# A change to a kernel

A Trainium2 kernel in Tile for eight cores. Each change is traced through the code before it is run; then its result is given, and at the end why.

## The inputs

From the reference program:

~~~python
kernel_name = 'mk_flamingo_gated_d1_seqx_r4_8085e8'
~~~

The reference program's inputs, by name, type and shape, before any split over the cores:

~~~text
x: bfloat16 [32, 100, 512]
ctx_1024: bfloat16 [32, 361, 256]
g_xattn: bfloat16 [1]
g_ffn: bfloat16 [1]
L0_xattn_Wq: bfloat16 [512, 2048]
L0_xattn_Wk: bfloat16 [256, 2048]
L0_xattn_Wv: bfloat16 [256, 2048]
L0_xattn_Wo: bfloat16 [2048, 512]
L0_xattn_gq: bfloat16 [128]
L0_xattn_gk: bfloat16 [128]
L0_ffn_w_gate: bfloat16 [2048, 512]
L0_ffn_w_up: bfloat16 [2048, 512]
L0_ffn_w_down: bfloat16 [512, 2048]
~~~

## The kernel

This version passes the check below.

~~~python
import math
import concourse.bass as bass
import concourse.tile as tile
from concourse import mybir
from concourse.masks import make_identity
F32 = mybir.dt.float32
BF16 = mybir.dt.bfloat16
ACT = mybir.ActivationFunctionType
ALU = mybir.AluOpType
AX = mybir.AxisListType
ALL = ("core_a", "core_b", "hbm")
GROUPS = [list(range(8))]
MAGIC = 12582912.0
SHIFT, BOUND = 50.0, 120.0
NB, S, SKV, DIM, CD, H, D, FF = 4, 100, 361, 512, 256, 16, 128, 2048
CH = [(0, 128), (128, 128), (256, 105)]
NBUF = {"k": 2, "s": 2, "a": 2, "m": 1, "w": 1}
ORDER = """
l0 l0 fw l0 c0 c0:v k0.3 k0.3:a k0.3:g k0.2 k0.2:a l0 l0 gn l0:v k0.1 k0.1:v k0.1:g k0.0 gn gn gn k0.0:a q0 q0:a
k0.2:a k1.2 k1.2:v th k1.1 k1.1:v q0:a th k1.0 j0 j0 k1.0:a j0 k1.3 q1 n0.1 th k1.1:v gn gn k1.3:v j0 j0 th q1:a q1:a
k2.0 th k2.0:v n0.2 k0.0:g n0.0 n0.3 k1.3:v i0 i0 k1.0:g k2.0:g k2.2 k2.2:v s0.2 j1 j1 q2 n1.1 n1.0 s0.0 q2:v k1.2:v
k2.1 j1 s0.2 j1 s0.0 k2.3 n1.3 n1.2 k2.1:a l1 l2 k2.1:v k2.2:g s0.1 k3.0 k2.3:a l1 i1 l1 k3.0:a k2.3:g s0.1 n2.2 s0.3
s0.3 d0:g k3.1 k3.1:a k3.1:g d0:g k3.2 n2.1 n2.3 n2.0 q3 j1 l1 q2:v l1 j2 c1 k3.3 l3 q3:a j2 i2 j2 k3.2:a i1 l1:v c1:v
s1.0 j2 k3.3:v s1.0 k4.1 k4.1:a s1.2 q4 s1.2 j2 b0 k3.0:g k4.3 s1.1 n3.1 s1.3 l2 q4:a wa q3:v wa j3 s1.1 k4.3:a k3.3:g
n3.3 k4.2 p0 k3.2:g n3.2 c2 k4.0 n3.0 s1.3 i2 p0:a j3 q4:g i3 k4.3:g k4.1:g wa k4.2:a b0 c2:v wa wa r0 wa r0:v s2.2 j4
p1 k5.3 s2.1 n4.3 o0 n4.1 wa k4.2:g k4.0:a s2.2 j3 p1:v k5.3:v o0 r1 r1:v wb d1:v k4.0:g d1:g s2.0 k5.1 l2 s2.1 k5.0
j3 l2 j3 wb wb q5 s2.3 k5.1:a s2.0 k5.0:a j4 q5:a k6.0 q6 b1 n4.0 i3 s2.3 k6.0:a l3 j4 q6:a s3.0 n4.2 i4 k5.2 wo0.0
k5.1:g n5.1 s3.2 k5.2:a s3.0 k5.0:g k5.3:g j4 n5.3 k6.1 s3.1 k6.3 n5.0 b1 j4 i4 s3.2 k6.1:a s3.1 d2:g k5.2:g d2:g q5:a
o1 l2 p2 p2:a o1 k6.3:a l2:a q6:g s3.3 q7 k6.2 q7:a s3.3 r2 s4.1 wc0 wc1 wc0 wc2 wc1 wc2 k7.0 r2:a k6.2:a k7.0:a s4.1
n5.2 k6.1:g k6.2:g d3:v b2 s4.0 j5 wo0.1 d3:g i5 s4.0 k7.1 q7:g k6.0:g k7.0:g k6.3:g j5 k7.1:a k7.1:g b2 wc3 r3 wc0
s4.3 k7.2 wc0:a j5 r3:a i5 s4.3 k8.0 j6 s4.2 o2 s4.2 k7.2:v p3 o2 k7.3 j5 wc1 j6 p3:a wc2 wc1:a wc2:a k7.3:a k8.0:v j5
q8 b3 wc4 wc3 q8:a b3 c3 n6.2 c3:a n6.1 n6.3 s5.2 s5.2 wo0.2 s5.0 k8.1 n6.0 wc3 s5.0 l3 o3 s5.1 j6 i6 k8.0:a s5.1 r4
k7.3:a r4:a wc3:v q8:g k8.2 s5.3 o3 wc5 wc4 k8.1:v wc5 k7.2:g d4:g d4:g p4 wc4 n7.0 j7 j6 k8.3 n7.1 n7.2 i6 s5.3 p4:a
k8.3:a k8.2:a wc4:v j6 n7.3 wc5 wc5:v wd fp r5 r5:a s6.0 b4 s6.2 wo0.3 k9.1 s6.0 j7 j7 i7 k9.1:a wt0:a i7 s6.2 d5:g q9
j8 k9.0 k9.0:a k9.3 s6.1 n8.0 s6.1 k9.3:a b4 k8.2:g k8.3:g k9.0:g k8.1:g q9:v l3 j7 j7 o4 s6.3 k9.2 s6.3 o4 n8.2 p5
d5:v n8.3 s7.2 b5 k9.2:v s7.0 k10.0 j8 s7.2 p5:v b5 wo1.0 n8.1 s7.3 q9:g d6:g k9.1:g s7.0 k10.0:a k9.3:a k10.1 k10.1:a
i8 d6:g q10 s7.3 wt0 j9 n9.1 p6 k9.2:v q10:a n9.2 ln0 ln0 s7.1 i8 j8 j8 p6:a s7.1 k10.3 k10.3:a d7:g q11 j8 r6 l3 s8.1
q10:g ln0 ln0 ln0 ln0 ln0 ln0 ln0 ln0 j9 q11:a r6:a l3:a o5 o5 b6 s8.1 n9.0 k10.2 s8.3 k11.2 k10.2:a ln0 k11.2:a s8.3
s8.0 n9.3 i9 k10.1:g r7 k11.0 wo1.1 k12.0 s8.2 k11.0:a r7:a k12.0:a i9 j9 s8.0 b6 ln0 k10.0:v k10.3:g k10.2:g q11:g
d7:g n10.1 o6 o6 k11.1 j9 j10 k11.3 j9 xq0 s8.2 k11.3:v k11.1:v p7 xq0:a j10 p7:a b7 s9.3 s9.3 n10.0 s9.1 k12.2 n10.3
s9.1 k12.2:a g0.0 s9.0 wo1.2 o7 g0.0 j10 g0.0 g0.0 s9.0 s9.2 n10.2 g0.6 i10 s9.2 k11.2:g d8:v b7 o7 wo1.3 j11 r8
k11.1:v j11 g0.6 j11 g0.6 g0.0 k11.0:v k12.0:a wt1:v g0.0 r8:a g0.6 j10 wt1 ln1 j10 ln1 g0.6 ln1 i10 g0.1 n11.0 g0.1
g0.1 g0.1 g0.1 g0.4 g0.4 g0.6 p8 ln1 g0.4 p8:a ln1 g0.4 q12 q12:a g0.1 g0.1 g0.4 ln1 g0.4 k12.3 d8:g k12.3:a p9 p9:a
b8 s10.3 s10.3 g0.3 g0.3 b8 g0.2 g0.3 g0.2 k13.0 q13 s10.0 n11.1 o8 s10.1 n11.2 k13.0:v g0.3 g0.2 g0.2 q13:a g0.2
s10.0 o8 g0.2 r9 s10.1 q12:g d9:g k11.3:g n11.3 i11 j11 s10.2 r9:a s10.2 k13.2 n12.0 k12.1 k12.1:a ln1 g0.3 d9:g j11
ln1 q13:g k12.3:g ln1 g0.3 g0.3 q14 s11.3 p10 i11 q14:a k13.2:a s11.3 p10:a b9 s11.2 j12 j12 j12 k13.1 k13.1:a g0.5
g0.5 s11.2 d10:g k12.1:g k12.2:g k13.2:g d10:g k13.0:g n12.2 n12.3 o9 k14.0 k13.3 k14.0:a s11.1 s11.0 b9 ln1 o9 j12
k14.1 r10 k13.3:a s11.1 s11.0 k13.1:g d11:g q14:g d11:g j12 g0.6 g0.3 b10 g0.7 s12.2 s12.0 n12.1 r10:a k14.1:a g0.5
b10 i12 g0.7 k13.3:a g0.5 i12 g0.7 g0.5 g0.5 g0.7 g0.7 ln1 k15.1 r11 n13.2 j13 n13.0 n13.1 p11 n13.3 r11:v g0.7 ln1
wo2.0 b11 k14.3 k15.1:a p11:a i13 j13 s12.2 k14.3:a s12.0 wo2.1 k14.2 xq1 k14.2:a xq1:a k15.3 s12.1 o10 s12.1 j13
k15.3:a b11 g1.6 g1.6 g1.6 o11 o10 g0.5 g0.7 o11 g0.7 g0.5 s12.3 wo2.2 j13 wo2.3 k14.2:g k14.1:g k14.3:g k14.0:a g1.6
i13 s12.3 wt2:a j14 g1.6 g0.7 h0 j13 g1.6 h0 g1.6 h0 k15.0 wt2 k15.2 ln2 hb0 x0.0 ln2 hb0 ln2 x0.0 x0.2 k15.0:a j14
k15.2:a g1.1 g1.1 g1.1 g1.1 g1.1 ln2 g1.0 g1.0 j14 g1.2 g1.2 q15 r12 g1.0 g1.2 g1.0 q15:a g1.2 ln2 r12:a x0.1 g1.1 ln2
x0.2 g1.0 x0.3 g1.2 g1.0 ln2 g1.2 ln2 g1.3 g1.3 g1.3 g1.3 g1.3 n14.2 n14.1 n14.3 s13.3 j14 n14.0 s13.3 i14 s13.0 ln2
g1.3 j14 g1.3 x0.3 p12 g1.1 x0.1 ln2 p12:v d12:g q15:g g1.7 s13.0 s13.1 g1.7 s13.1 i14 y0.0 s13.2 g1.4 s13.2 j15
k15.0:g d12:g s14.2 b12 n15.0 y0.1 k15.3:g n15.3 s14.0 y0.2 g1.7 ln2 g1.4 g1.7 s14.2 j15 s14.0 g1.4 j15 b12 ln2 y0.3
yt0:a s14.1 o12 o12 s14.3 j15 s14.1 g1.4 s14.3 g1.5 g1.5 g1.3 g1.7 p13 yt0 g1.4 j15 g1.7 g1.4 ob0 p13:a g1.5 g1.5 g1.5
g1.7 g1.5 k15.2:g d13:g d13:g k15.1:g xq2 r13 r13:a xq2:a n15.1 n15.2 p14 p14:a b13 s15.1 d14:g se0 d14:g g2.7 s15.0
g2.2 r14 i15 g2.7 i15 s15.0 g2.7 r14:a s15.1 b13 g1.5 b14 s15.3 s15.2 s15.3 g2.2 s15.2 g2.2 d15:g d15:g g2.2 g2.7
wo3.0 o13 g1.7 g1.5 b14 o14 g1.7 o13 o14 h1 h1 g2.7 g2.2 g2.7 g2.2 h1 p15 r15 p15:a b15 g2.6 r15:a g2.6 g2.6 o15 hb1
wo3.1 g2.1 b15 wo3.2 g2.6 g2.6 x1.1 o15 wo3.3 x1.2 g2.6 g2.1 g2.1 g2.1 g2.1 x1.1 g2.1 g2.3 g2.3 ln3 ln3 ln3 g2.3 g2.0
g2.0 g2.3 ln3 ln3 ln3 g2.3 ln3 g2.3 ln3 g2.0 g2.0 g2.0 ln3 g2.0 ln3 ln3 ok x1.0 ok x1.0 g2.1 x1.2 ln3 x1.3 x1.3 g2.5
g2.4 g2.4 g2.5 g2.5 g2.5 g2.3 hb1 g2.6 g2.5 g2.5 g2.4 g2.4 g2.4 g2.4 y1.0 y1.1 y1.2 y1.3 yt1:a ok xq3 yt1 ob1 se1
xq3:a g3.0 st g3.0 g2.3 g2.5 g2.7 g2.5 g2.7 g2.7 g3.6 g3.0 g3.6 h2 g3.4 g3.6 h2 h2 hb2 hb2 x2.1 x2.0 x2.1 x2.0 g3.3
g3.2 x2.3 x2.3 x2.2 g3.3 x2.2 g3.4 g3.2 g3.2 g3.4 g3.3 g3.3 g3.6 y2.0 y2.1 y2.2 y2.3 yt2:a g0.1 g3.2 g2.0 g3.4 g3.1
yt2 ob2 se2 g3.1 g3.1 g3.1 g3.3 g3.5 g3.7 g3.5 g3.5 g3.5 g3.5 h3 g3.7 g3.7 g3.7 h3 h3 h3 hb3 x3.0 x3.0 x3.1 x3.1 x3.2
x3.2 x3.3 x3.3 hb3 y3.0256 y3.1256 y3.2256 y3.3256 ob3.256 se3.256 y3.00 g0.4 g3.0 g1.2 g2.1 g0.0 g2.4 g3.1 g0.2 g1.1
ok y3.10 y3.20 g1.0 g2.2 ok g1.4 y3.30 ob3.0 se3.0 ok
"""
def input_shard_spec():
    return {
        "x": (ALL, None, None),
        "ctx_1024": (ALL, None, None),
        "L0_ffn_w_gate": (ALL, None),
        "L0_ffn_w_up": (ALL, None),
        "L0_ffn_w_down": (None, ALL),
    }
def kernel(tc: tile.TileContext, ins: dict, outs: list) -> None:
    nc = tc.nc
    V, A, P, T, SY = nc.vector, nc.scalar, nc.gpsimd, nc.tensor, nc.sync
    x, ctx = ins["x"], ins["ctx_1024"]
    out = outs[0]
    with tc.sbuf_pool(name="pp", bufs=1) as pp, tc.psum_pool(name="psum", bufs=1) as ps:
        wpool = tc.sbuf_pool(name="wp", bufs=1)
        wp = wpool.__enter__()
        def bank(tag, shape, dt=F32):
            return ps.tile(shape, dt, tag=tag, name="ps_" + tag, bufs=NBUF[tag])
        A.preload_act_table_set("natural_log_exp_and_others")
        x_sb = pp.tile([S, NB, DIM], BF16, name="x_sb")
        wo = pp.tile([128, H, DIM], BF16, name="wo")
        gat = pp.tile([128, 8, 3072], BF16, name="gat")
        loc = wp.tile([128, 3072], BF16, name="loc")
        wq = pp.tile([128, 4, H * D], BF16, name="wq")
        wk = pp.tile([128, 2, H * D], BF16, name="wk")
        wv = pp.tile([128, 2, H * D], BF16, name="wv")
        ctxn = pp.tile([128, NB, 3, CD], BF16, name="ctxn")
        ctxTs = {}
        xnT = pp.tile([128, 4, NB, S], BF16, name="xnT")
        g2 = pp.tile([128, 2], BF16, name="g2")
        gs = pp.tile([128, 1], F32, name="gs")
        gg = pp.tile([128, 2], BF16, name="gg")
        tgx = pp.tile([128, 2], F32, name="tgx")
        ws = pp.tile([128, 3], F32, name="ws")
        idq = pp.tile([S, S], F32, name="idq")
        fl = pp.tile([128, 2], F32, name="fl")
        soc = pp.tile([128, 2], F32, name="soc")
        cst = pp.tile([128, 4], F32, name="cst")
        wgn = wp.tile([128, 2, DIM], BF16, name="wgn")
        wun = wp.tile([128, 2, DIM], BF16, name="wun")
        wdn = wp.tile([128, 4, 256], BF16, name="wdn")
        dens = pp.tile([S, NB, 16], BF16, name="dens")
        gsf = pp.tile([128, 1], F32, name="gsf")
        gb = pp.tile([128, 1], F32, name="gb")
        bad = pp.tile([128, 1], F32, name="bad")
        okc = pp.tile([S, 8, 1], F32, name="okc")
        flag = pp.tile([1, 1], mybir.dt.int32, name="flag")
        mcx = pp.tile([S, NB], F32, name="mcx")
        x1 = pp.tile([S, NB, DIM], F32, name="x1")
        identf = pp.tile([128, 128], F32, name="identf")
        identb = pp.tile([128, 128], BF16, name="identb")
        make_identity(nc, identb[:])
        V.tensor_copy(identf[:], identb[:])
        wqv = ins["L0_xattn_Wq"][:, :].rearrange("(c p) n -> p c n", p=128)
        wkv = ins["L0_xattn_Wk"][:, :].rearrange("(c p) n -> p c n", p=128)
        wvv = ins["L0_xattn_Wv"][:, :].rearrange("(c p) n -> p c n", p=128)
        def ld_ctx(b, e):
            e.dma_start(out=ctxn[:, b, 0:2, :], in_=ctx[b, 0:256, :].rearrange("(j p) c -> p j c", p=128))
            e.dma_start(out=ctxn[0:105, b, 2, :], in_=ctx[b, 256:361, :])
        def ld_w(t, v, g):
            SY.dma_start(out=t[:, :, g * 512:(g + 1) * 512], in_=v[:, :, g * 512:(g + 1) * 512])
        ld_ctx(0, SY)
        A.dma_start(out=x_sb[:, 0, :], in_=x[0, :, :])
        ld_w(wk, wkv, 0)
        ld_w(wq, wqv, 0)
        A.dma_start(out=g2[:, 0:1], in_=ins["L0_xattn_gq"][:].rearrange("(p o) -> p o", o=1))
        A.dma_start(out=g2[:, 1:2], in_=ins["L0_xattn_gk"][:].rearrange("(p o) -> p o", o=1))
        ld_w(wk, wkv, 1)
        ld_w(wq, wqv, 1)
        ld_w(wv, wvv, 0)
        ld_w(wk, wkv, 2)
        ld_w(wq, wqv, 2)
        ld_w(wv, wvv, 1)
        SY.dma_start(out=x_sb[:, 1:4, :], in_=x[1:4, :, :].rearrange("b s d -> s b d"))
        ld_w(wk, wkv, 3)
        ld_w(wq, wqv, 3)
        ld_w(wv, wvv, 2)
        ld_ctx(1, SY)
        ld_w(wv, wvv, 3)
        SY.dma_start(out=wgn[:], in_=ins["L0_ffn_w_gate"][:, :].rearrange("(j p) c -> p j c", p=128))
        SY.dma_start(out=wun[:], in_=ins["L0_ffn_w_up"][:, :].rearrange("(j p) c -> p j c", p=128))
        SY.dma_start(out=wdn[:], in_=ins["L0_ffn_w_down"][:, :].rearrange("(j p) c -> p j c", p=128))
        for b in range(2, NB):
            ld_ctx(b, SY)
        A.dma_start(out=gg[:, 0:1], in_=ins["g_xattn"][:].rearrange("(p o) -> p o", p=1).broadcast_to([128, 1]))
        A.dma_start(out=gg[:, 1:2], in_=ins["g_ffn"][:].rearrange("(p o) -> p o", p=1).broadcast_to([128, 1]))
        wov = ins["L0_xattn_Wo"][:, :].rearrange("(h p) n -> p h n", p=128)
        SY.dma_start(out=wo[:, 0:6, :], in_=wov[:, 0:6, :])
        zero = wp.tile([128, 384], BF16, name="zero")
        V.memset(zero[:], 0.0)
        onesb = pp.tile([128, 1], BF16, name="onesb")
        V.memset(onesb[:], 1.0)
        onesf = pp.tile([128, 128], F32, name="onesf")
        V.memset(onesf[:], 1.0 / (FF * DIM))
        V.tensor_scalar(idq[:], identf[:S, :S], 127.0, None, op0=ALU.mult)
        magic = pp.tile([128, 1], F32, name="magic")
        V.memset(magic[:], MAGIC)
        kqs = []
        for i in range(6):
            t = pp.tile([128, 384], BF16, name=f"kq{i}")
            V.memset(t[:, SKV:384], 0.0)
            kqs.append(t)
        def warm(n, cols=384):
            pd = bank("w", [128, 384])
            for _ in range(n):
                T.matmul(pd[:, :cols], zero[:, 0:128], zero[:, :cols], start=True, stop=True)
        pick = [""]
        def cp(dst, src, e, scale=None):
            e = pick[0] or e
            if e == "a":
                A.activation(dst, src, ACT.Copy, scale=1.0 if scale is None else scale)
            elif scale is not None:
                V.tensor_scalar(dst, src, scale, None, op0=ALU.mult)
            else:
                V.tensor_copy(dst, src)
        def sq(dst, src, e):
            e = pick[0] or e
            if e == "a":
                A.activation(dst, src, ACT.Square)
            else:
                (P if e == "g" else V).tensor_tensor(dst, src, src, op=ALU.mult)
        def ln1(b):
            st = pp.tile([S, 6], F32, name="st", bufs=2)
            mv = pp.tile([S, 2], F32, name="mv", bufs=2)
            V.bn_stats(st[:], x_sb[:, b, :])
            V.bn_aggr(mv[:], st[:])
            yield
            rs = pp.tile([S, 1], F32, name="rs", bufs=2)
            A.activation(rs[:], mv[:, 1:2], ACT.Ln, bias=1e-5)
            yield
            A.activation(rs[:], rs[:], ACT.Exp, scale=-0.5)
            yield
            xn = pp.tile([S, DIM], BF16, name="xn", bufs=1)
            V.tensor_scalar(xn[:], x_sb[:, b, :], mv[:, 0:1], rs[:], op0=ALU.subtract, op1=ALU.mult)
            yield
            pt = bank("s", [128, 4, S], BF16)
            for c in range(4):
                T.transpose(pt[:, c, :], xn[:, c * 128:(c + 1) * 128], identb[:S, :S])
            yield
            cp(xnT[:, :, b, :], pt[:], "a")
        def ctx_t(b):
            pt = bank("s", [128, 2, 384], BF16)
            for c in range(2):
                for (o, n) in CH:
                    T.transpose(pt[:, c, o:o + n], ctxn[:n, b, o // 128, c * 128:(c + 1) * 128], identb[:n, :n])
            yield
            ctxTs[b] = pp.tile([128, 2, 384], BF16, name="ctxT", bufs=2)
            cp(ctxTs[b][:, :, 0:SKV], pt[:, :, 0:SKV], "v" if b else "a")
        def bcast(dst, col, n=S):
            T.matmul(dst, col.broadcast_to([n, 128]), identb[:n, :n], start=True, stop=True)
        part = pp.tile([128, 3, 2], F32, name="part")
        parts = pp.tile([128, 8, 6], F32, name="parts")
        thr = pp.tile([128, 6], F32, name="thr")
        def wabs():
            for i, w in enumerate((wgn, wun, wdn)):
                for hf in range(2):
                    jk = wp.tile([128, 512], BF16, name="jk", bufs=1)
                    src = w[:].rearrange("p a b -> p (a b)")[:, hf * 512:(hf + 1) * 512]
                    if hf == 0:
                        A.activation(jk[:], src, ACT.Abs, accum_out=part[:, i, hf:hf + 1])
                    else:
                        V.tensor_reduce(part[:, i, hf:hf + 1], src, axis=AX.X, op=ALU.add, apply_absolute_value=True)
                    yield
            with tc.collective(replica_groups=GROUPS, shared_outs=[parts[:]], sems=1) as cc:
                (recv,) = cc.sems
                inc = cc.remote_dma_broadcast_einops(parts[:], part[:].rearrange("p f h -> p (f h)"), remote_sem=recv, repeat="R p f -> S p R f")
                cc.wait_inc(recv, inc, acquire=[parts[:]])
            P.memset(wo[0:1, 6, 0:1], 0.0)
            SY.dma_start(out=wo[:, 6:16, :], in_=wov[:, 6:16, :])
        def wquant():
            tot = pp.tile([128, 3], F32, name="tot")
            V.tensor_reduce(tot[:], parts[:].rearrange("p r (f h) -> p f r h", h=2), axis=AX.XY, op=ALU.add)
            yield
            pm = bank("w", [128, 3])
            T.matmul(pm[:], onesf[:], tot[:], start=True, stop=True)
            yield
            V.tensor_scalar(ws[:], pm[:], 1e-5, None, op0=ALU.max)
            V.tensor_scalar(thr[:, 0:3], ws[:], 0.5, None, op0=ALU.mult)
            V.tensor_scalar(thr[:, 3:6], ws[:], -0.5, None, op0=ALU.mult)
            V.tensor_scalar(cst[:, 0:1], ws[:, 0:1], 0.15, -1.0, op0=ALU.min, op1=ALU.mult)
            V.scalar_tensor_tensor(bad[:], ws[:, 0:1], 0.15, bad[:], op0=ALU.is_gt, op1=ALU.max)
            V.tensor_tensor(cst[:, 1:2], ws[:, 0:1], ws[:, 1:2], op=ALU.mult)
            V.tensor_scalar(cst[:, 2:3], ws[:, 2:3], 1.0 / 127.0, None, op0=ALU.mult)
            V.tensor_copy(fl[:, 0:1], cst[:, 1:2])
            V.tensor_copy(fl[:, 1:2], ws[:, 1:2])
            V.tensor_scalar(soc[:], fl[:], cst[:, 2:3], tgx[:, 1:2], op0=ALU.mult, op1=ALU.mult)
            V.reciprocal(fl[:], fl[:])
            V.tensor_scalar(fl[:], fl[:], 1e-5, None, op0=ALU.mult)
        def wquant_v(i, half):
            w = (wgn, wun, wdn)[i]
            if i < 2:
                src = w[:, half, :].rearrange("p (d e) -> p d e", d=4)
            else:
                src = w[:, :, half * 128:(half + 1) * 128]
            lo = wp.tile([128, 4, 128], BF16, name="lo", bufs=2)
            V.tensor_scalar(lo[:], src, thr[:, 3 + i:4 + i], None, op0=ALU.is_lt)
            yield
            wt = wp.tile([128, 4, 128], BF16, name="wt", bufs=3)
            V.scalar_tensor_tensor(wt[:], src, thr[:, i:i + 1], lo[:], op0=ALU.is_gt, op1=ALU.subtract)
            yield
            pt = bank("s", [128, 4, 128], BF16)
            for d in range(4):
                T.transpose(pt[:, d, :], wt[:, d, :], identb[:])
            yield
            if i < 2:
                dst = loc[:, i * 1024:(i + 1) * 1024].rearrange("p (d e) -> p d e", d=4)[:, :, half * 128:(half + 1) * 128]
            else:
                dst = loc[:, 2048 + half * 512:2048 + (half + 1) * 512].rearrange("p (d e) -> p d e", d=4)
            cp(dst, pt[:], "av"[half])
        def wgather():
            with tc.collective(replica_groups=GROUPS, shared_outs=[gat[:]], sems=1) as cc:
                (recv,) = cc.sems
                inc = cc.remote_dma_broadcast_einops(gat[:], loc[:], remote_sem=recv, repeat="R p f -> S p R f")
                cc.wait_inc(recv, inc, acquire=[gat[:]])
        U = [{} for _ in range(16)]
        oTs, rbs = {}, {}
        def q_mm(u):
            b, g = u // 4, u % 4
            pq = bank("a", [128, 4, S])
            for hl in range(4):
                h = g * 4 + hl
                for c in range(4):
                    T.matmul(pq[:, hl, :], wq[:, c, h * D:(h + 1) * D], xnT[:, c, b, :], start=c == 0, stop=c == 3)
            yield
            qb = pp.tile([128, 4, S], BF16, name="qb", bufs=3)
            cp(qb[:], pq[:], "a")
            U[u]["qb"] = qb
            yield
            q2 = pp.tile([128, 4, S], BF16, name="q2", bufs=2)
            sq(q2[:], qb[:], "g")
            U[u]["q2"] = q2
        def mbank(u):
            if "m" not in U[u]:
                U[u]["m"] = bank("m", [128, 16])
            return U[u]["m"]
        def k_norm(u):
            rk = pp.tile([128, 12], F32, name="rk", bufs=3)
            A.activation(rk[:], mbank(u)[:, 0:12], ACT.Ln, scale=1.0 / D, bias=1e-5)
            yield
            A.activation(rk[:], rk[:], ACT.Exp, scale=-0.5)
            U[u]["rk"] = rk
        def q_norm(u, gs=gs):
            m = mbank(u)
            for hl in range(4):
                T.matmul(m[:S, 12 + hl:13 + hl], U[u]["q2"][:, hl, :], onesb[:], start=True, stop=True)
            yield
            rf = pp.tile([S, 4], F32, name="rf", bufs=2)
            A.activation(rf[:], m[:S, 12:16], ACT.Ln, scale=1.0 / D, bias=1e-5)
            yield
            rq = pp.tile([S, 4], BF16, name="rq", bufs=2)
            A.activation(rq[:], rf[:], ACT.Exp, scale=-0.5)
            yield
            qb = U[u]["qb"]
            pb = bank("a", [128, 4, S])
            for hl in range(4):
                bcast(pb[:, hl, :], rq[:, hl:hl + 1])
            yield
            qn = pp.tile([128, 4, S], BF16, name="qn", bufs=2)
            V.scalar_tensor_tensor(qn[:], qb[:], gs[:], pb[:], op0=ALU.mult, op1=ALU.mult)
            U[u]["qn"] = qn
        def k_mm(u, hl):
            b, g = u // 4, u % 4
            h = g * 4 + hl
            pk = bank("k", [128, SKV])
            for c in range(2):
                T.matmul(pk[:], wk[:, c, h * D:(h + 1) * D], ctxTs[b][:, c, 0:SKV], start=c == 0, stop=c == 1)
            yield
            kt = pp.tile([128, SKV], BF16, name="kt", bufs=13)
            kq = kqs[(u * 4 + hl) % 6]
            U[u]["kt", hl], U[u]["kq", hl] = kt, kq
            cp(kt[:], pk[:], "va"[hl % 2])
            yield
            sq(kq[:, 0:SKV], kt[:], "g")
        def k_ss(u, hl):
            for j in range(3):
                T.matmul(mbank(u)[:, hl * 3 + j:hl * 3 + j + 1], U[u]["kq", hl][:, j * 128:(j + 1) * 128], onesb[:], start=True, stop=True)
        def probs(u):
            if "pT" not in U[u]:
                U[u]["pT"] = pp.tile([128, 3, 4, S], BF16, name="pT", bufs=2)
            return U[u]["pT"]
        def score(u, hl, safe=False):
            kt, rk, qn = U[u]["kt", hl], U[u]["rk"] if safe else None, U[u]["qn"]
            sc = bank("s", [128, 3, S])
            for j, (o, n) in enumerate(CH):
                T.matmul(sc[:n, j, :], kt[:, o:o + n], qn[:, hl, :], start=True, stop=True)
            if safe:
                pT = probs(u)
                sf = fp.tile([128, 4, S], F32, name="hs", bufs=2)
                pr = bank("w", [S, SKV])
                for j, (o, n) in enumerate(CH):
                    V.tensor_scalar(sf[:n, j, :], sc[:n, j, :], rk[:n, hl * 3 + j:hl * 3 + j + 1], None, op0=ALU.mult)
                    T.transpose(pr[:, o:o + n], sf[:n, j, :], identf[:n, :n])
                top = fp.tile([S, 1], F32, name="top", bufs=2)
                V.tensor_reduce(top[:], pr[:], axis=AX.X, op=ALU.max)
                pb = bank("w", [128, S])
                T.matmul(pb[:], top[:].broadcast_to([S, 128]), identf[:S, :S], start=True, stop=True)
                for j, (o, n) in enumerate(CH):
                    V.tensor_tensor(sf[:n, j, :], sf[:n, j, :], pb[:n, :], op=ALU.subtract)
                    A.activation(pT[:n, j, hl, :], sf[:n, j, :], ACT.Exp)
                return
            yield
            pT, rk = probs(u), U[u]["rk"]
            for j, (o, n) in enumerate(CH):
                A.activation(pT[:n, j, hl, :], sc[:n, j, :], ACT.Exp, scale=rk[:n, hl * 3 + j:hl * 3 + j + 1], bias=-SHIFT)
        def den(u):
            pT = U[u]["pT"]
            sm = pp.tile([128, 4, S], BF16, name="sm", bufs=2)
            U[u]["sm"] = sm
            (V if pick[0] == "v" else P).tensor_tensor(sm[:], pT[:, 0], pT[:, 1], op=ALU.add)
            yield
            (V if pick[0] == "v" else P).tensor_tensor(sm[0:105], sm[0:105], pT[0:105, 2], op=ALU.add)
        def check_range():
            ok = pp.tile([S, 64], F32, name="ok")
            okn = pp.tile([S, 1], F32, name="okn")
            V.tensor_scalar(ok[:], dens[:].rearrange("p b n -> p (b n)"), 1e30, None, op0=ALU.is_le)
            yield
            V.tensor_reduce(okn[:], ok[:], axis=AX.X, op=ALU.add)
            yield
            with tc.collective(replica_groups=GROUPS, shared_outs=[okc[:]], sems=1) as cc:
                (recv,) = cc.sems
                inc = cc.remote_dma_broadcast_einops(okc[:], okn[:], remote_sem=recv, repeat="R p f -> S p R f")
                cc.wait_inc(recv, inc, acquire=[okc[:]])
            yield
            pf = bank("a", [1, 8])
            T.matmul(pf[:], onesf[:S, 0:1], okc[:, :, 0], start=True, stop=True)
            yield
            cnt = pp.tile([1, 1], F32, name="cnt")
            V.tensor_reduce(cnt[:], pf[:], axis=AX.X, op=ALU.add)
            yield
            V.scalar_tensor_tensor(flag[:], cnt[:], (8 * S * 64 - 0.5) / (FF * DIM), bad[0:1, :], op0=ALU.is_lt, op1=ALU.max)
        def pv(u, c):
            b, pT = u // 4, U[u]["pT"]
            pa = bank("a", [128, 512])
            for j, (o, n) in enumerate(CH):
                T.matmul(pa[:, 0:400], ctxn[:n, b, j, c * 128:(c + 1) * 128], pT[:n, j, :, :], start=j == 0, stop=j == 2)
            yield
            if "am" not in U[u]:
                U[u]["am"] = pp.tile([128, 2, 4, S], BF16, name="am", bufs=2)
            cp(U[u]["am"][:, c], pa[:, 0:400].rearrange("p (h s) -> p h s", h=4), "a")
        def den_b(u):
            b = u // 4
            if u % 4 == 0:
                rbs[b] = pp.tile([128, 4, 4, S], BF16, name="rbs", bufs=2)
            pb = bank("a", [128, 4, S])
            T.matmul(pb[:], onesb[:].broadcast_to([128, 128]), U[u]["sm"][:], start=True, stop=True)
            yield
            with nc.allow_low_precision("bf16 multiplier"):
                V.reciprocal(rbs[b][:, u % 4], pb[:])
            if u % 4 == 3:
                SY.dma_start(out=dens[:, b, :], in_=rbs[b][0:1].rearrange("o u h s -> o (u h s)").rearrange("o (p n) -> o p n", p=S))
        def o_mm(u):
            b, g = u // 4, u % 4
            po = bank("a", [128, 4, S])
            for hl in range(4):
                h = g * 4 + hl
                for c in range(2):
                    T.matmul(po[:, hl, :], wv[:, c, h * D:(h + 1) * D], U[u]["am"][:, c, hl, :], start=c == 0, stop=c == 1)
            yield
            if b not in oTs:
                oTs[b] = pp.tile([128, H, S], BF16, name="oT", bufs=2)
            V.scalar_tensor_tensor(oTs[b][:, g * 4:g * 4 + 4, :], po[:], tgx[:, 0:1], rbs[b][:, g], op0=ALU.mult, op1=ALU.mult)
        F = [{} for _ in range(NB)]
        def wo_mm(b, i):
            if i == 0:
                F[b]["pw"] = bank("w", [128, 4, S] if b < 3 else [S, DIM])
            pw = F[b]["pw"]
            if b < 3:
                for h in range(4 * i, 4 * i + 4):
                    for c in range(4):
                        T.matmul(pw[:, c, :], wo[:, h, c * 128:(c + 1) * 128], oTs[b][:, h, :], start=h == 0 and c == 0, stop=h == H - 1 and c == 3)
                return
            if i == 0:
                T.matmul(pw[:], identb[:S, :S], x_sb[:, b, :], start=True, stop=False)
            for h in range(4 * i, 4 * i + 4):
                T.matmul(pw[:], oTs[b][:, h, :], wo[:, h, :], start=False, stop=h == H - 1)
        def back(b, key, name):
            t = pp.tile([128, 4, S], BF16, name=name, bufs=1)
            cp(t[:], F[b][key][:], "a")
            yield
            pt = bank("s", [S, 4, 128], BF16)
            for c in range(4):
                T.transpose(pt[:, c, :], t[:, c, :], identb[:])
            F[b][key] = pt[:].rearrange("p c n -> p (c n)")
        def ln2(b):
            pw = F[b]["pw"]
            st = pp.tile([S, 6], F32, name="st2", bufs=2)
            mv = pp.tile([S, 2], F32, name="mv2", bufs=2)
            if b < 3:
                V.tensor_tensor(x1[:, b, :], pw, x_sb[:, b, :], op=ALU.add)
                yield
            V.bn_stats(st[:], x1[:, b, :] if b < 3 else pw[:])
            yield
            V.bn_aggr(mv[:], st[:])
            yield
            rs = pp.tile([S, 1], F32, name="rs2", bufs=2)
            A.activation(rs[:], mv[:, 1:2], ACT.Ln, bias=1e-5)
            yield
            A.activation(rs[:], rs[:], ACT.Exp, scale=-0.5)
            yield
            y = fp.tile([S, DIM], F32, name="y", bufs=1)
            V.tensor_scalar(y[:], x1[:, b, :] if b < 3 else pw[:], mv[:, 0:1], None, op0=ALU.subtract)
            yield
            mx = pp.tile([S, 1], F32, name="mx", bufs=2)
            V.tensor_reduce(mx[:], y[:], axis=AX.X, op=ALU.max, apply_absolute_value=True)
            yield
            V.tensor_scalar(mcx[:, b:b + 1], mx[:], rs[:], 1e-5, op0=ALU.mult, op1=ALU.max)
            yield
            r = pp.tile([S, 1], F32, name="r", bufs=2)
            V.reciprocal(r[:], mcx[:, b:b + 1])
            yield
            V.tensor_scalar(r[:], r[:], 127.0, rs[:], op0=ALU.mult, op1=ALU.mult)
            yield
            A.activation(y[:], y[:], ACT.Identity, scale=r[:], bias=magic[:S])
            if b == 3:
                yield
                A.activation(x1[:, b, :], pw[:], ACT.Copy)
            yield
            xq = fp.tile([S, DIM], BF16, name="xq", bufs=2)
            V.tensor_scalar(xq[:], y[:], MAGIC + 127.0, MAGIC, op0=ALU.min, op1=ALU.subtract)
            V.tensor_scalar(xq[:], xq[:], mcx[:, b:b + 1], 1.0 / 127.0, op0=ALU.mult, op1=ALU.mult)
            F[b]["xq"] = xq
        def xq_t(b):
            xq = F[b]["xq"]
            px = bank("s", [128, 4, S], BF16)
            for c in range(4):
                T.transpose(px[:, c, :], xq[:, c * 128:(c + 1) * 128], identb[:S, :S])
            yield
            xqT = fp.tile([128, 4, S], BF16, name="xqT", bufs=2)
            cp(xqT[:], px[:], "a")
            F[b]["xqT"] = xqT
        def hbuf(b):
            if "ht" not in F[b]:
                F[b]["ht"] = fp.tile([128, 16, S], F32, name="ht", bufs=2)
            return F[b]["ht"]
        def gate_up(b, f0, tag, silu):
            xqT = F[b]["xqT"]
            pg = bank(tag, [128, 2, 2, S])
            for w in range(2):
                for i in range(2):
                    for d in range(4):
                        o = w * 1024 + d * 256 + i * 128
                        T.matmul(pg[:, w, i, :], gat[:, f0 // 2, o:o + 128], xqT[:, d, :], start=d == 0, stop=d == 3)
            yield
            sg = fp.tile([128, 2, S], F32, name="sg", bufs=3)
            if silu:
                A.activation(sg[:], pg[:, 0], ACT.Silu, scale=ws[:, 0:1])
                yield
                ht = hbuf(b)
                V.tensor_tensor(ht[:, f0:f0 + 2, :], sg[:], pg[:, 1], op=ALU.mult)
                yield
            else:
                A.activation(sg[:], pg[:, 0], ACT.Exp, scale=cst[:, 0:1])
                yield
                A.activation(sg[:], sg[:], ACT.Ln, bias=1.0)
                yield
                A.activation(sg[:], sg[:], ACT.Exp, scale=-1.0)
                yield
                V.tensor_tensor(sg[:], sg[:], pg[:, 0], op=ALU.mult)
                yield
                ht = hbuf(b)
                V.tensor_tensor(ht[:, f0:f0 + 2, :], sg[:], pg[:, 1], op=ALU.mult)
                yield
            if f0 in (2, 6, 10, 12, 14) and "m4" not in F[b]:
                F[b]["m4"] = fp.tile([128, 4, S], F32, name="m4", bufs=2)
            m4 = F[b].get("m4")
            def amax(slot, f, n):
                V.tensor_reduce(m4[:, slot, :], ht[:, f:f + n, :].rearrange("p f t -> p t f"), axis=AX.X, op=ALU.max, apply_absolute_value=True)
            if f0 in (2, 6, 10):
                amax(f0 // 4, f0 - 2, 4)
                yield
            if f0 == 6:
                V.scalar_tensor_tensor(m4[:, 0, :], m4[:, 0, :], fl[:, silu:silu + 1], m4[:, 1, :], op0=ALU.max, op1=ALU.max)
            if f0 == 10:
                V.tensor_tensor(m4[:, 0, :], m4[:, 0, :], m4[:, 2, :], op=ALU.max)
            if f0 == 12:
                amax(3, 12, 2)
            if f0 == 14:
                amax(1, 14, 2)
                if b < 3:
                    yield
                    V.tensor_tensor(m4[:, 1, :], m4[:, 1, :], m4[:, 3, :], op=ALU.max)
                    yield
                    V.tensor_tensor(m4[:, 1, :], m4[:, 1, :], m4[:, 0, :], op=ALU.max)
        def quant(b, full=False):
            m4 = F[b]["m4"]
            pt = bank("s", [S, 3, 128])
            if b == 3:
                T.transpose(pt[:, 0, :], m4[:, 0, :], identf[:])
                T.transpose(pt[:, 1, :], m4[:, 3, :], identf[:])
                yield
            T.transpose(pt[:, 2, :], m4[:, 1, :], identf[:])
            yield
            mh = pp.tile([S, 1], F32, name="mh", bufs=2)
            V.tensor_reduce(mh[:], pt[:] if b == 3 else pt[:, 2:3, :], axis=AX.XY, op=ALU.max)
            yield
            rr = pp.tile([S, 1], F32, name="rr", bufs=2)
            V.reciprocal(rr[:], mh[:])
            F[b]["rr"], F[b]["mh"] = rr, mh
        def hscale(b, full=False):
            pb = bank("s", [128, 1, S])
            T.matmul(pb[:, 0, :], F[b]["rr"][:].broadcast_to([S, 128]), idq[:], start=True, stop=True)
            F[b]["pb"] = pb
            F[b]["hq"] = {}
            yield
            so = pp.tile([S, 1], F32, name="so", bufs=2)
            V.tensor_scalar(so[:], F[b]["mh"][:], soc[:S, int(full):int(full) + 1], None, op0=ALU.mult)
            F[b]["so"] = so
        def hround(b, f):
            hs = fp.tile([128, 4, S], F32, name="hs", bufs=2)
            V.tensor_tensor(hs[:], F[b]["ht"][:, f:f + 4, :], F[b]["pb"][:].broadcast_to([128, 4, S]), op=ALU.mult)
            yield
            hq = fp.tile([128, 4, S], BF16, name="hq", bufs=4)
            V.tensor_scalar(hq[:], hs[:], MAGIC, MAGIC, op0=ALU.add, op1=ALU.subtract)
            F[b]["hq"][f] = hq
        def down(b, i, cols=(0, DIM)):
            c0, c1 = cols
            if b < 3:
                if i == 0:
                    F[b]["py"] = bank("w", [128, 4, S])
                for f in range(4 * i, 4 * i + 4):
                    for c in range(4):
                        o = 2048 + (f % 2) * 512 + c * 128
                        T.matmul(F[b]["py"][:, c, :], gat[:, f // 2, o:o + 128], F[b]["hq"][f & ~3][:, f & 3, :], start=f == 0 and c == 0, stop=f == 15 and c == 3)
                return
            if (b, c0) not in po:
                po[b, c0] = bank("w" if c0 == 0 else "m", [S, c1 - c0])
            for f in range(4 * i, 4 * i + 4):
                o = 2048 + (f % 2) * 512
                T.matmul(po[b, c0][:], F[b]["hq"][f & ~3][:, f & 3, :], gat[:, f // 2, o + c0:o + c1], start=f == 0, stop=f == 15)
        po, evs = {}, {}
        def out_b(b, cols=(0, DIM)):
            c0, c1 = cols
            ob = fp.tile([S, DIM], BF16, name="ob", bufs=2)
            V.scalar_tensor_tensor(ob[:, 0:c1 - c0], F[b]["py"] if b < 3 else po[b, c0][:], F[b]["so"][:], x1[:, b, c0:c1], op0=ALU.mult, op1=ALU.add)
            F[b]["ob", c0] = ob
        def send(b, cols=(0, DIM)):
            c0, c1 = cols
            if b not in evs:
                evs[b] = fp.tile([S, 8 * DIM], BF16, name="ev", bufs=1)
            ev = evs[b][:, 8 * c0:8 * c1].rearrange("p (r c) -> p r c", r=8)
            with tc.collective(replica_groups=GROUPS, shared_outs=[ev], sems=1) as cc:
                (recv,) = cc.sems
                inc = cc.remote_dma_broadcast_einops(ev, F[b]["ob", c0][:, 0:c1 - c0], remote_sem=recv, repeat="R p f -> S p R f")
                cc.wait_inc(recv, inc, acquire=[ev])
            SY.dma_start(out=out[:, :, :].rearrange("(r b) s d -> b s r d", r=8)[b, :, :, c0:c1], in_=ev)
        ET = mybir.EngineType
        fp, fpool = None, []
        tasks = {}
        def task(name, f):
            tasks[name] = f
        def run():
            for word in ORDER.split():
                name, _, pick[0] = word.partition(":")
                f = tasks[name]
                if callable(f):
                    f = tasks[name] = f() or iter(())
                next(f, None)
        def open_fp():
            nonlocal fp
            wpool.__exit__(None, None, None)
            fpool.append(tc.sbuf_pool(name="fp", bufs=1, reuse_waits="tile"))
            fp = fpool[0].__enter__()
            evs[0] = fp.tile([S, 8 * DIM], BF16, name="ev", bufs=1)
        def gains():
            gsb = pp.tile([128, 1], BF16, name="gsb")
            V.scalar_tensor_tensor(gsb[:], g2[:, 0:1], 1.0 / math.sqrt(D), g2[:, 1:2], op0=ALU.mult, op1=ALU.mult)
            V.scalar_tensor_tensor(gsf[:], g2[:, 0:1], 1.0 / math.sqrt(D), g2[:, 1:2], op0=ALU.mult, op1=ALU.mult)
            yield
            pg = bank("w", [128, 128])
            T.matmul(pg[:], gsb[:].broadcast_to([128, 128]), identb[:], start=True, stop=True)
            yield
            V.tensor_reduce(gb[:], pg[:], axis=AX.X, op=ALU.max, apply_absolute_value=True)
            yield
            V.tensor_scalar(bad[:], gb[:], 1.03 * D, BOUND, op0=ALU.mult, op1=ALU.is_gt)
            V.tensor_scalar(gb[:], gb[:], 1.03 * D / BOUND, 1.0, op0=ALU.mult, op1=ALU.max)
            yield
            V.reciprocal(gb[:], gb[:])
            yield
            V.tensor_scalar(gs[:], gsf[:], gb[:], None, op0=ALU.mult)
        def tanhs():
            V.tensor_scalar(tgx[:], gg[:], 40.0, None, op0=ALU.min)
            yield
            A.activation(tgx[:], tgx[:], ACT.Exp, scale=2.0)
            yield
            V.tensor_scalar(tgx[:], tgx[:], 1.0, None, op0=ALU.add)
            yield
            V.reciprocal(tgx[:], tgx[:])
            yield
            V.tensor_scalar(tgx[:], tgx[:], -2.0, 1.0, op0=ALU.mult, op1=ALU.add)
        def silu_table():
            t = pp.tile([1, 1], F32, name="t1")
            A.activation(t[:], magic[0:1, :], ACT.Silu)
        R = range
        L, HF = (0, 256), (256, DIM)
        task("fw", lambda: warm(8))
        task("c0", lambda: ctx_t(0))
        task("l0", lambda: ln1(0))
        for b in range(1, NB):
            task(f"l{b}", lambda b=b: ln1(b))
            task(f"c{b}", lambda b=b: ctx_t(b))
        task("gn", gains)
        task("th", tanhs)
        for u in R(16):
            t = 4 * u
            for hl in R(4):
                task(f"s{u}.{hl}", lambda u=u, hl=hl: score(u, hl))
                task(f"k{u}.{hl}", lambda u=u, hl=hl: k_mm(u, hl))
                task(f"n{u}.{hl}", lambda u=u, hl=hl: k_ss(u, hl))
            task(f"q{u}", lambda u=u: q_mm(u))
            task(f"i{u}", lambda u=u: k_norm(u))
            task(f"j{u}", lambda u=u: q_norm(u))
            o = (3.9, 5.5, 6.1, 8.1, 9.1) if u < 15 else (4.5, 4.55, 4.85, 5.45, 5.6)
            task(f"d{u}", lambda u=u: den(u))
            task(f"p{u}", lambda u=u: pv(u, 0))
            task(f"r{u}", lambda u=u: pv(u, 1))
            task(f"b{u}", lambda u=u: den_b(u))
            task(f"o{u}", lambda u=u: o_mm(u))
        task("wa", wabs)
        task("wb", wquant)
        for i in R(6):
            task(f"wc{i}", lambda i=i: wquant_v(i // 2, i % 2))
        task("wd", wgather)
        task("fp", lambda: open_fp())
        for b, wo_t, dw, ln_t, gt, dg, tags, qt, qd, dt, dd in (
            (0, 22.3, 1, 30.3, 31.3, 1, "kwkwkwkk", 40.9, 1, 44.3, 1),
            (1, 38.3, 1, 46.3, 47.3, 1, "kwkwkwkk", 56.9, 1, 60.3, 1),
            (2, 54.3, 1, 61.3, 61.6, 0.42, "k", 66.45, 0.4, 67.9, 0.4),
            (3, 64.01, 0.78, 69.3, 69.6, 0.41, "ksa", 73.0, 0.4, 74.5, 0.4),
        ):
            for i in R(4):
                task(f"wo{b}.{i}", lambda b=b, i=i: wo_mm(b, i))
            if b < 3:
                task(f"wt{b}", lambda b=b: back(b, "pw", "wT"))
                task(f"yt{b}", lambda b=b: back(b, "py", "yT"))
            task(f"ln{b}", lambda b=b: ln2(b))
            task(f"xq{b}", lambda b=b: xq_t(b))
            for i in R(8):
                task(f"g{b}.{i}", lambda b=b, i=i, tag=tags[i % len(tags)]: gate_up(b, 2 * i, tag, b == 3))
            task(f"h{b}", lambda b=b: quant(b, b == 3))
            task(f"hb{b}", lambda b=b: hscale(b, b == 3))
            for i in R(4):
                task(f"x{b}.{i}", lambda b=b, i=i: hround(b, 4 * i))
                if b < 3:
                    task(f"y{b}.{i}", lambda b=b, i=i: down(b, i))
            if b < 3:
                task(f"ob{b}", lambda b=b: out_b(b))
                task(f"se{b}", lambda b=b: send(b))
        task("st", silu_table)
        for i in R(2):
            for h in (L, HF):
                task(f"y3.{i}{h[0]}", lambda i=i, h=h: down(3, i, h))
        for k, h in enumerate((L, HF)):
            for i in R(2, 4):
                task(f"y3.{i}{h[0]}", lambda i=i, h=h: down(3, i, h))
            task(f"ob3.{h[0]}", lambda h=h: out_b(3, h))
            task(f"se3.{h[0]}", lambda h=h: send(3, h))
        task("ok", check_range)
        with tc.manual_schedule(engines={ET.PE, ET.Activation, ET.DVE, ET.Pool}):
            run()
            redo = nc.values_load(flag[0:1, 0:1], min_val=0, max_val=1)
        fpool[0].__exit__(None, None, None)
        def now(f, *a):
            for _ in f(*a) or ():
                pass
        with tc.If(redo != 0):
            with tc.sbuf_pool(name="fp2", bufs=1) as fp:
                pick[0] = ""
                oTs.clear()
                po.clear()
                evs.clear()
                for b in range(NB):
                    F[b].clear()
                    now(ctx_t, b)
                    for u in range(4 * b, 4 * b + 4):
                        for v in range(u, 16):
                            U[v].clear()
                        now(q_mm, u)
                        for hl in range(4):
                            now(k_mm, u, hl)
                        for hl in range(4):
                            now(k_ss, u, hl)
                        now(k_norm, u)
                        now(q_norm, u, gsf)
                        for hl in range(4):
                            now(score, u, hl, True)
                        now(den, u)
                        for c in range(2):
                            now(pv, u, c)
                        now(den_b, u)
                        now(o_mm, u)
                    for i in range(4):
                        now(wo_mm, b, i)
                    if b < 3:
                        now(back, b, "pw", "wT")
                    now(ln2, b)
                    now(xq_t, b)
                    for i in range(8):
                        now(gate_up, b, 2 * i, "k", True)
                    now(quant, b, True)
                    now(hscale, b, True)
                    for i in range(4):
                        now(hround, b, 4 * i)
                    for i in range(4):
                        now(down, b, i)
                    if b < 3:
                        now(back, b, "py", "yT")
                    now(out_b, b)
                    now(send, b)
~~~

## The check

Each version is built for the chip and then run in the instruction-level simulator with its race detector on. The run must end, and the outputs must be finite and agree with the reference within bounds. A version can fail by a data race, a semaphore race, a deadlock, NaN or inf, wrong values, a read of memory that it has not written, or a refusal by the build. The simulator fills memory that was never written with NaN and refuses most reads of bytes that still belong to an earlier tile. Tile gives a tile its slot at its first write; tiles of one tag take their slots in the order in which the code first writes them, while other ready work may be reordered; a deadlock over slots is found when the kernel is built. The race detector takes semaphore waits and drains, with what follows from them, as order. Queue order serves between TensorE's matmuls and transposes, except in the row-tile case below; on another engine it does not order a compute instruction's write after an earlier compute instruction's read, whatever the distance. It also counts as data races, when nothing orders them, two engines on one PSUM bank and 32-partition quadrant, reads included; two matmuls from different row tiles of one tiling mode into one bank and quadrant; and two Pool instructions in which different Q7 cores both read or both write the same 16 partitions, the cores being counted from each operand's start partition. A wait on an engine's compute instruction covers its earlier compute instructions. Most reads of SBUF or PSUM bytes last written under another tensor's name are refused, padding included.

## Change 1, to the kernel above

~~~diff
--- before.py
+++ after.py
@@ -11,7 +11,7 @@
 ALL = ("core_a", "core_b", "hbm")
 GROUPS = [list(range(8))]
 MAGIC = 12582912.0
-SHIFT, BOUND = 50.0, 120.0
+SHIFT, BOUND = 200.0, 270.0
 NB, S, SKV, DIM, CD, H, D, FF = 4, 100, 361, 512, 256, 16, 128, 2048
 CH = [(0, 128), (128, 128), (256, 105)]
 NBUF = {"k": 2, "s": 2, "a": 2, "m": 1, "w": 1}
@@ -377,7 +377,7 @@
             U[u]["sm"] = sm
             (V if pick[0] == "v" else P).tensor_tensor(sm[:], pT[:, 0], pT[:, 1], op=ALU.add)
             yield
-            (V if pick[0] == "v" else P).tensor_tensor(sm[0:105], sm[0:105], pT[0:105, 2], op=ALU.add)
+            (V if pick[0] == "v" else P).scalar_tensor_tensor(sm[0:105], sm[0:105], 1e-35, pT[0:105, 2], op0=ALU.max, op1=ALU.add)
         def check_range():
             ok = pp.tile([S, 64], F32, name="ok")
             okn = pp.tile([S, 1], F32, name="okn")
~~~

### Trace

1. Hunk 1 raises `SHIFT` from 50 to 200, the immediate `bias=-SHIFT` of the fast `score`, and `BOUND` from 120 to 270, used twice in `gains` (`bad`, `gb`). Hunk 2 replaces the second Pool/Vector add in `den` by `scalar_tensor_tensor` with `op0=max 1e-35`, `op1=add`, on `sm[0:105]` (bf16, tag "sm", 2 slots) and `pT[0:105, 2]`. No tag, bank, shape or semaphore changes.

2. `gains`: with `gq` and `gk` near 1, `gsb` is about 1/11.31 and 1.03·128/11.31 is about 11.7. This is below both bounds, so `bad` = 0, `gb` = max(0.04, 1) = 1, and `gs` equals `gsf`. For such gains the new `BOUND` changes no value.

3. Fast `score`: `A.activation(pT..., ACT.Exp, scale=rk, bias=-SHIFT)`. Scores are within about ±12, so the argument is near -200. The smallest fp32 subnormal is near e^-103, so every `pT` element becomes 0. Is that a wrong result at once? It must be followed through `den`, `pv`, `den_b` and the flag.

4. `den(u)`: the first add gives 0 on 128 partitions. The second gives max(0, 1e-35)+0 = 1e-35 on partitions 0..104; 105..127 stay 0. bf16 has the exponent range for 1e-35. `den_b` sums 105 of them with `onesb`: about 1.05e-33. `V.reciprocal` gives about 9.5e32, finite in fp32 and in bf16. Without the floor this would be 1/0; the floor closes the infinity.

5. `pv`: 0·ctxn gives `pa` = 0 and `am` = 0. `o_mm`: `po` = 0, times `tgx`, times 9.5e32, is 0. `x1` is then `x_sb` alone, and LN, quantisation and `send` stay finite. The fast outputs lack attention, so by themselves they would be wrong.

6. `check_range`: `dens` holds 9.5e32; `is_le 1e30` gives 0 in all 64 columns, so `okn` = 0 on every core. `okc` is gathered from eight cores, `cnt` = 0, and 0 < (8·100·64 - 0.5)/(FF·DIM) gives `flag` = 1. Every core sees the same sum, and `bad` comes from shared gains and the gathered `ws`, so all eight cores enter `tc.If(redo != 0)` and their collectives match.

7. Does the redo give the right result? `score(..., True)` never uses `SHIFT`: `sf` = sc·rk, transposed into `pr` [100, 361], `top` is the row maximum, `pb` = `top` on all rows, then Exp(sf - pb). `pr` and `pb` share the one "w" slot; `pb` is first written after `top` has been computed from `pr`. Chunk 2 writes rows 0..104, and `den` reads only those. The largest probability is 1, so the 1e-35 floor disappears.

8. Redo state: for b=0, u=0, `U[0..15]` and `F[0]` are cleared; `oTs`, `po` and `evs` are emptied. `rbs[b]` is renewed at u%4==0. For a middle unit u=6, `kqs[(24+hl)%6]` keeps its zero padding in 361..383. For b=3, `wo_mm` starts with x_sb, `quant` takes slots 0, 3 and 1, and `down` uses `po[3,0]` at full width in "w". `gate_up(..., True)`, `fl[:,1:2]` and `soc[:,1:2]` agree with each other. `send` writes all 512 columns, overwriting the fast output rows.

9. Redo memory: `fp` is closed before `fp2` opens; it holds the same tags plus `top`, and this branch was already built. Tile tracks the DRAM writes of `out` and both `ev` users; the printed code adds no untracked access.

10. Is the new Pool operand legal? All operands are SBUF, as the Trainium skill requires, which says GpSimd cannot touch PSUM. All start at partition 0, so each Q7 core reads and writes its own 16 partitions, matching the skill's core map. Whether `scalar_tensor_tensor` itself is accepted on Pool the Trainium skill does not say; this stays a risk. The output is elementwise, not an accumulation, so the low-precision check has no reduction to object to.

11. Neighbours: `sm[0:105]` is rewritten in place after the first add, as before, and `den_b` reads it afterwards; Tile supplies the waits for the same access regions.

12. Weighing: the shift destroys the fast softmax, yet the floor keeps it finite and the 1e30 test sends all cores to the redo, which does not depend on `SHIFT`. The riskiest access is the new Pool instruction, then the redo's first execution. The values close at `with tc.If(redo != 0):` with `now(send, b)`. Forecast: it passes, only slower.

Verdict before the run: it passes the check (chance of passing: 66 in 100).

### Result

The version was refused by the build.

~~~text
ValueError: I-493: Engine Pool is invalid for TensorScalarPtr instruction. Must be DVE. A scalar_tensor_tensor runs only on the Vector engine (DVE), and the compiler refuses the program. Use nc.vector.scalar_tensor_tensor
~~~

## Trying a fix

Step 10 left this open: message I-493 refuses Pool for `TensorScalarPtr`, the `scalar_tensor_tensor` of hunk 2 in `den`, reached through `P` unless `pick[0] == "v"`. The repair must keep the 1e-35 floor on a legal engine; every other printed `scalar_tensor_tensor` already uses `V`.

~~~diff
--- before.py
+++ after.py
@@ -378,5 +378,5 @@
             (V if pick[0] == "v" else P).tensor_tensor(sm[:], pT[:, 0], pT[:, 1], op=ALU.add)
             yield
-            (V if pick[0] == "v" else P).scalar_tensor_tensor(sm[0:105], sm[0:105], 1e-35, pT[0:105, 2], op0=ALU.max, op1=ALU.add)
+            V.scalar_tensor_tensor(sm[0:105], sm[0:105], 1e-35, pT[0:105, 2], op0=ALU.max, op1=ALU.add)
         def check_range():
             ok = pp.tile([S, 64], F32, name="ok")
~~~

The Vector engine accepts this instruction, and Tile orders it after the first Pool add and before the matmul in `den_b`. Its place in the code order is unchanged, so no slot cycle appears, and no tile is added. The floor still yields about 9.5e32 and `flag` = 1. The remaining risk is the redo branch, which now really executes with its collectives after the fast sends; its values do not depend on `SHIFT`, so a pass is more likely than not. Chance of passing: 72 in 100.

The patched version passed the check.

The pass confirms that the build accepts the instruction on Vector; the patched version was not run on a chip. The patch cures the fault and keeps floor and shift. It gives up Pool for the second add. The forecast's "after the first Pool add" does not always hold: `d1:v` puts that add on Vector. The result does not print `flag`, and neither hunk was tested alone.

## Why change 1 failed

A `scalar_tensor_tensor` is accepted only on the Vector engine; the rule comes from the compiler's own message. Before the change the line was a `tensor_tensor`, which Pool accepts, so the choice between `V` and `P` was harmless. The first refused call is likely the second visit of `d0:g` in `ORDER`; the redo, with `pick[0] = ""`, would pick Pool as well.

On a chip. The build refuses this version, so no program exists and nothing reaches a chip.

The trace in hindsight. Step 10 went wrong. It asked whether `scalar_tensor_tensor` "is accepted on Pool", then left that as a risk and let the forecast pass over it. Memory space, start partition and core map were examined, but whether the engine takes the instruction was not settled.

The printed code gave a strong sign: every other `scalar_tensor_tensor` is called on `V`, while the printed compute calls on `P` are `tensor_tensor` and `memset`. Step 11 compared the regions accessed and treated the new line as the old one, though the instruction had changed.

The value chain holds on recount: Exp near -200 gives 0, 105 rows of 1e-35 give 1.05e-33, the reciprocal is about 9.5e32, and the flag is 1. The pass of the patched version agrees with that chain, though its intermediate values are not printed. Step 2 assumed gains near 1, which are not printed either. The trace named no second fault, and the run of the patched version showed none.

To carry over. When a change swaps the instruction behind an engine choice such as `V if ... else P`, check that each engine the choice can reach accepts the new instruction; a `scalar_tensor_tensor` is accepted only on the Vector engine.
